# A change to a kernel

A Trainium2 kernel in raw Bass. Each change is traced through the code before it is run; then its result is given, and at the end why.

## The inputs

From the reference program:

~~~python
kernel_name = 'mk_xattn_ffn_d4_seqx_r8_f6d955'
~~~

The reference program's inputs, by name, type and shape:

~~~text
x: float32 [4, 512, 128]
ctx_1024: float32 [4, 32, 128]
mask_Bx1xS2_if1: int32 [4, 1, 32]
mask_BxSxS2_if1: int32 [4, 512, 32]
L0_xattn_Wq: float32 [128, 128]
L0_xattn_Wk: float32 [128, 128]
L0_xattn_Wv: float32 [128, 128]
L0_xattn_Wo: float32 [128, 128]
L0_ffn_gate_w: float32 [128, 8]
L0_ffn_fc_w: float32 [8, 128, 512]
L0_ffn_proj_w: float32 [8, 512, 128]
L1_xattn_Wq: float32 [128, 128]
L1_xattn_bq: float32 [128]
L1_xattn_Wk: float32 [128, 128]
L1_xattn_bk: float32 [128]
L1_xattn_Wv: float32 [128, 128]
L1_xattn_bv: float32 [128]
L1_ffn_Wr: float32 [128, 8]
L1_ffn_br: float32 [8]
L1_ffn_W1: float32 [8, 128, 256]
L1_ffn_b1: float32 [8, 256]
L1_ffn_W2: float32 [8, 256, 128]
L1_ffn_b2: float32 [8, 128]
L2_xattn_Wq: float32 [128, 1024]
L2_xattn_Wkv: float32 [128, 2048]
L2_xattn_Wout: float32 [1024, 128]
L2_xattn_bout: float32 [128]
L2_ffn_w1: float32 [512, 128]
L2_ffn_conv_w: float32 [512, 1, 3]
L2_ffn_conv_b: float32 [512]
L2_ffn_w2: float32 [128, 512]
L3_xattn_Wq: float32 [128, 128]
L3_xattn_bq: float32 [128]
L3_xattn_Wk: float32 [128, 128]
L3_xattn_bk: float32 [128]
L3_xattn_Wv: float32 [128, 128]
L3_xattn_bv: float32 [128]
L3_xattn_Wo: float32 [128, 128]
L3_xattn_bo: float32 [128]
L3_ffn_w_gate: float32 [128, 8]
L3_ffn_w_gate_up: float32 [8, 128, 1024]
L3_ffn_w_down: float32 [8, 512, 128]
~~~

## The kernel

This version passes the check below. Parts that the changes do not touch are left out, as marked.

~~~python
from contextlib import ExitStack
import concourse.bass as bass
from concourse import mybir
F32 = mybir.dt.float32
F32R = mybir.dt.float32r
BF16 = mybir.dt.bfloat16
I32 = mybir.dt.int32
ACT = mybir.ActivationFunctionType
ALU = mybir.AluOpType
AX = mybir.AxisListType
P = 128
B, S, D = 4, 512, 128
# ... lines 13 to 16 left out
TILES = B * S // P
BT = S // P
GROUPS = 2
GT = TILES // GROUPS
GB = B // GROUPS
E, TOPK = 8, 2
# ... lines 23 to 25 left out
NT = (GT * P * TOPK + E * (P - 1)) // P
# ... lines 27 to 55 left out
def build(nc, p0, p1, p3, cols, rows, bias, x, mask0, mask3, fc0, pj0, fc1, pj1, fc3, pj3,
          wkv, wq2, wout2, w1t, w2t, cw, out):
    ctx = ExitStack()
    with ctx:
        def sb(name, shape, dt):
            return ctx.enter_context(nc.sbuf_tensor(name, shape, dt))
        def sem(name):
            return ctx.enter_context(nc.semaphore(name))
# ... lines 64 to 69 left out
        bank = [ctx.enter_context(nc.psum_tensor(f"bank{i}", [P, 512], F32)) for i in range(8)]
# ... lines 71 to 73 left out
        ones_bf = sb("ones_bf", [P, P], BF16)
# ... lines 75 to 138 left out
        gates = sb("gates", [P, TOPK, TILES], F32)
# ... lines 140 to 143 left out
        slot_f = sb("slot_f", [P, TOPK, GT], F32)
        slot_i = sb("slot_i", [P, TOPK, TILES], I32)
# ... lines 146 to 222 left out
        in_w0, in_mask0 = (
            sem(n) for n in ("in_w0", "in_mask0"))
        in_x = [sem(f"in_x{g}") for g in range(GROUPS)]
        in_raw = [sem(f"in_raw{i}") for i in range(RAW)]
        zeroed, const_ready, pool_chain, dve_chain = (
            sem(n) for n in ("zeroed", "const_ready", "pool_chain", "dve_chain"))
        zeros_ready, xn_ready = (
            sem(n) for n in ("zeros_ready", "xn_ready"))
        setup_mm, setup_evac, m_evac, ctx4_ready, mrow_ready = (
            sem(n) for n in ("setup_mm", "setup_evac", "m_evac", "ctx4_ready", "mrow_ready"))
        xt_mm, xt_ready = (
            sem(n) for n in ("xt_mm", "xt_ready"))
        s_mm, s_sub, s_exp, pt_mm, pt_ready = (
            sem(n) for n in ("s_mm", "s_sub", "s_exp", "pt_mm", "pt_ready"))
        o_mm, o_norm, ot_mm, ot_ready, wo_mm, x_added = (
            sem(n) for n in ("o_mm", "o_norm", "ot_mm", "ot_ready", "wo_mm", "x_added"))
        lg_mm, both_ready, rank_mm, routed, dl_ready, ex_ready = (
            sem(n) for n in ("lg_mm", "both_ready", "rank_mm", "routed", "dl_ready", "ex_ready"))
        scattered = [sem(f"scattered{g}") for g in range(GROUPS)]
        y_stored = [sem(f"y_stored{i}") for i in range(RING)]
        gathered = [[sem(f"gathered{g}{k}") for k in range(TOPK)] for g in range(GROUPS)]
        x_loaded = [sem(f"x_loaded{i}") for i in range(RING)]
        w_split = sem("w_split")
        ex_t, ex_xh, ex_xl, ex_up, ex_act = (
            sem(n) for n in ("ex_t", "ex_xh", "ex_xl", "ex_up", "ex_act"))
        ex_ht, ex_hh, ex_hl, ex_dn, ex_y = (
            sem(n) for n in ("ex_ht", "ex_hh", "ex_hl", "ex_dn", "ex_y"))
        stored = sem("stored")
        in_w1, in_w3, in_col, in_row, in_bias, in_rows, in_mask3, in_l2, in_ff2 = (
            sem(n) for n in ("in_w1", "in_w3", "in_col", "in_row", "in_bias", "in_rows", "in_mask3", "in_l2", "in_ff2"))
        s1_mm, s1_evac, s2_mm, s2_evac, s2_act, r_mm, r_evac = (
            sem(n) for n in ("s1_mm", "s1_evac", "s2_mm", "s2_evac", "s2_act", "r_mm", "r_evac"))
        a1_s, a1_sub, a1_exp, a1_p, a1_pt, a1_ptc, a1_o, a1_added = (
            sem(n) for n in ("a1_s", "a1_sub", "a1_exp", "a1_p", "a1_pt", "a1_ptc", "a1_o", "a1_added"))
        x2_n, x2_t, x2_xl, x2_q, x2_m, x2_e, x2_o, x2_ot, x2_otc, x2_y, x2_yc, x2_mm, x2_added = (
            sem(n) for n in ("x2_n", "x2_t", "x2_xl", "x2_q", "x2_m", "x2_e", "x2_o", "x2_ot", "x2_otc", "x2_y", "x2_yc",
                             "x2_mm", "x2_added"))
        fs_sum, fs_mm, fs_ready = (sem(n) for n in ("fs_sum", "fs_mm", "fs_ready"))
        f2_xq, f2_xt, f2_xh, f2_xl, f2_h, f2_z, f2_zq, f2_qt, f2_qtc, f2_dn, f2_added = (
            sem(n) for n in ("f2_xq", "f2_xt", "f2_xh", "f2_xl", "f2_h", "f2_z", "f2_zq", "f2_qt", "f2_qtc",
                             "f2_dn", "f2_added"))
        ex_mul = sem("ex_mul")
        experts_known = sem("experts_known")
# ... lines 266 to 271 stand in the diff
        bias1 = bias_rows[:, 0:E * 256].rearrange("i (e f) -> i e f", e=E)
        bias2 = bias_rows[:, E * 256:].rearrange("i (e f) -> i e f", e=E)
        bias_flat = bias_dram.rearrange("i p c -> i (p c)")
        oT = wkv_s[:, INNER:2 * INNER].rearrange("p (c r) -> p c r", c=IC)
        kq = wkv_s[:, 0:INNER]
        zq = w1_s[:, :].bitcast(BF16).rearrange("p (i f) -> p i f", i=2)
        def y_banks_of(layer):
            return [bank[7]] if layer["up"] > layer["f"] else [bank[7], bank[3]]
        block = ctx.enter_context(nc.Block())
        @block.sync
        def _(sp):
            x_v = x.rearrange("(g t p) d -> g p t d", g=GROUPS, p=P)
            sp.dma_start(X[:, 0:GT, :], x_v[0]).then_inc(in_x[0], 16)
            sp.dma_start(w0[:, :], p0).then_inc(in_w0, 16)
            sp.dma_start(mask0_i[:, :, :], mask0).then_inc(in_mask0, 16)
            sp.dma_start(X[:, GT:TILES, :], x_v[1]).then_inc(in_x[1], 16)
            sp.dma_start(bias_s[:, :], bias).then_inc(in_bias, 16)
            sp.dma_start(col[:, :], cols).then_inc(in_col, 16)
            sp.dma_start(row[:, :], rows).then_inc(in_row, 16)
            sp.dma_start(w1[:, :], p1).then_inc(in_w1, 16)
            sp.dma_start(w3[:, :], p3).then_inc(in_w3, 16)
            def load_weights(n0, matrices):
                for i, (src, width) in enumerate(matrices):
                    n = n0 + i
                    if n >= RAW:
                        sp.wait_ge(w_split, n - RAW + 1)
                    dst = raw[:, n % RAW, 0:width]
                    if src.shape[0] != P:
                        src = src.rearrange("(c p) d -> p c d", p=P)
                        dst = dst.rearrange("p (c d) -> p c d", d=D)
                    sp.dma_start(dst, src).then_inc(in_raw[n % RAW], 16)
            sp.wait_ge(zeros_ready, 1)
            for g in range(GROUPS):
                sp.dma_start(xs_tiles[g].rearrange("t p d -> p t d"),
                             zeros[:, :].unsqueeze(1).broadcast_to([P, NT, D])).then_inc(zeroed, 16)
            load_weights(0, [(w[e], 512) for e in range(E) for w in (fc0, pj0)])
            def experts(layer):
                base = layer * SLOTS
                def load(g, t, s):
                    sp.dma_start(xrow[s][:, :],
                                 xs_tiles[g][bass.ds(t - g * NT, 1)].rearrange("a p d -> p (a d)")).then_inc(x_loaded[s], 16)
                def store(g, t, s):
                    sp.wait_ge(ex_y, t + base + 1)
# ... lines 315 to 322 left out
                sp.wait_ge(scattered[0], 16 * TOPK * GT * (layer + 1))
                if layer:
# ... lines 325 to 330 left out
                while t < SLOTS:
                    ends = [e for e in (NT, NT + LAG, SLOTS) if e > t]
                    rounds = (ends[0] - t) // RING if t % RING == 0 else 0
                    if t == NT:
                        sp.wait_ge(scattered[1], 16 * TOPK * GT * (layer + 1))
# ... lines 336 to 380 left out
        def _(pool):
# ... lines 382 to 387 left out
            pool.sem_inc(zeros_ready, 1)
# ... lines 389 to 392 left out
            pool.memset(ones_bf[:, :], 1.0)
# ... lines 394 to 398 left out
            link(pool.affine_select(out=head_mask[:, :], in_=head_mask[:, :], compare_op=ALU.is_ge, fill=0.0,
                                    base=0, pattern=[[-DK, H]], channel_multiplier=1))
            link(pool.affine_select(out=head_mask[:, :], in_=head_mask[:, :], compare_op=ALU.is_ge, fill=0.0,
                                    base=DK - 1, pattern=[[DK, H]], channel_multiplier=-1))
            link(pool.affine_select(out=chunk_mask[:, :], in_=chunk_mask[:, :], compare_op=ALU.is_ge, fill=0.0,
                                    base=0, pattern=[[-K, HPC]], channel_multiplier=1))
            link(pool.affine_select(out=chunk_mask[:, :], in_=chunk_mask[:, :], compare_op=ALU.is_ge, fill=0.0,
                                    base=K - 1, pattern=[[K, HPC]], channel_multiplier=-1))
            link(pool.affine_select(out=before_bf[:, :], in_=ones_bf[:, :], compare_op=ALU.is_ge, fill=0.0,
                                    base=-1, pattern=[[1, P]], channel_multiplier=-1))
            bm = batch_mask[:, :].rearrange("p (b k) -> p b k", b=B)
            link(pool.affine_select(out=bm, in_=bm, compare_op=ALU.is_ge, fill=0.0,
                                    base=0, pattern=[[-K, B], [0, K]], channel_multiplier=1))
            link(pool.affine_select(out=bm, in_=bm, compare_op=ALU.is_ge, fill=0.0,
                                    base=K - 1, pattern=[[K, B], [0, K]], channel_multiplier=-1))
            link(pool.affine_select(out=late[:, :], in_=late[:, :], compare_op=ALU.is_ge, fill=0.0,
                                    base=-K, pattern=[[0, 1]], channel_multiplier=1))
            pool.iota(expert_i[:, :], [[-1, E]], base=E, channel_multiplier=0)
            pool.iota(tile_i[:, :, :], [[1, NT], [0, E]], base=0, channel_multiplier=0).then_inc(const_ready, 1)
            pool.wait_ge(const_ready, 1)
            pool.tensor_copy(prefer[:, :], expert_i[:, :])
            pool.tensor_copy(tile_no[:, :, :], tile_i[:, :, :])
            pool.tensor_copy(ident_bf[:, :], ident[:, :])
            for scan in (inc_a[:, :], inc_b[:, :], ahead_a[:, :, :, :], ahead_b[:, :, :, :]):
                ins = pool.memset(scan, 0.0)
            link(ins)
            pool.sem_inc(const_ready, 1)
            def split(n0, matrices):
                for i, dst in enumerate(matrices):
                    n = n0 + i
                    src = raw[:, n % RAW, 0:dst.shape[2]]
                    pool.wait_ge(in_raw[n % RAW], 16 * (n // RAW + 1))
                    link(pool.tensor_copy(dst[:, 0, :], src))
                    pool.tensor_tensor(dst[:, 1, :], src, dst[:, 0, :].bitcast(F32),
                                       ALU.subtract).then_inc(w_split, 1)
            def scatter(r):
                g = r % GROUPS
                if r == 0:
                    pool.wait_ge(zeroed, 16 * GROUPS)
                pool.wait_ge(routed, r + 1)
                for k in range(TOPK):
                    for j in range(GT):
                        t = g * GT + j
# ... lines 442 to 447 stand in the diff
                    pool.wait_ge(y_stored[i], 16 * (m // GROUPS * uses(SLOTS, i) + uses((g + 1) * NT, i)))
                for k, dst in enumerate((XNR[:, g * GT:(g + 1) * GT, :], YG[g][:, :, :])):
                    for j in range(GT):
                        t = g * GT + j
                        pool.indirect_dma_start(
                            out=dst[:, j, :], out_offset=None, in_=ys_dram[g],
                            in_offset=bass.IndirectOffsetOnAxis(ap=slot_i[:, k, t:t + 1], axis=0)).then_inc(gathered[g][k], 16)
            split(0, [w[:, e, :, :] for e in range(E) for w in (WA, WB)])
            w1_halves = [WC[:, e, :, c:c + 256] for e in range(E) for c in (0, 256)]
            split(N_W1, w1_halves[:-RAW])
            scatter(0)
            scatter(1)
            split(N_W3 - RAW, w1_halves[-RAW:])
            link(pool.memset(score_rows[:, :, :], 0.0))
            pool.affine_select(out=score_rows[:, :, :].rearrange("p b (h k) -> p (b h) k", h=H),
                               in_=score_rows[:, :, :].rearrange("p b (h k) -> p (b h) k", h=H),
                               compare_op=ALU.not_equal, fill=1.0, base=-PARTS, pattern=[[0, B * H], [-1, K]],
                               channel_multiplier=1).then_inc(sel_ready, 1)
            gather(0)
            gather(1)
            scatter(2)
            scatter(3)
            gather(2)
            gather(3)
            pool.wait_ge(ex_dn, 2 * SLOTS)
            split(N_W3, [WC[:, e, :, :] for e in range(E)])
            pool.wait_ge(x2_added, 1)
            split(N_D3, [WB[:, e, :, :] for e in range(E)])
            pool.wait_ge(f2_added, TILES)
            split(N_U3, [WA[:, e, :, :] for e in range(E)])
            scatter(4)
            scatter(5)
            gather(4)
            gather(5)
        @block.scalar
        def _(act):
            def evac_xt(n, batches=range(B)):
                for q in batches:
                    act.wait_ge(xt_mm, turn_of(n, q) + 1)
                    act.activation(XT[:, q * BT:(q + 1) * BT, :], bank[4 + q][:, :].rearrange("p (t c) -> p t c", c=P),
                                   ACT.Copy).then_inc(xt_ready, 1)
            def setup(i):
# ... lines 490 to 510 left out
            def experts(layer):
                L = MOE[layer]
                f = L["f"]
                nc_f = f // P
                base = layer * SLOTS
# ... lines 516 to 625 left out
        def _(dve):
# ... lines 627 to 666 left out
            def mask_row():
                dve.wait_ge(in_mask0, 16)
                dve.tensor_scalar(mrow, mask0_i[:, :, :].unsqueeze(2).broadcast_to([1, B, H, K]),
# ... lines 670 to 678 left out
            def keys(i):
# ... lines 680 to 683 left out
                else:
# ... lines 685 to 687 left out
                    dve.tensor_copy(bq_cols[:, :, :].rearrange("p a b -> p (a b)")[:, 0::B + 1], bq3.broadcast_to([P, B]))
                    link(dve.tensor_scalar(kT[:, :, :], kps, bk3, None, ALU.add))
                for b in range(B):
                    dve.tensor_tensor(kbd[:, b, :, :], kT[:, b, :].unsqueeze(1).broadcast_to([P, H, K]),
                                      head_mask[:, :].unsqueeze(2).broadcast_to([P, H, K]), ALU.mult).then_inc(setup_evac, 1)
# ... lines 693 to 696 left out
            def values(i):
                dve.wait_ge(setup_mm, (i + 1) * (B + 2))
                for b in range(B):
                    v = bank[3][:, b * P:(b + 1) * P].rearrange("p (c h d) -> p c h d", c=HC, h=HPC)
                    dve.tensor_tensor(VB[:, b, :, 0:HPC * DK].rearrange("p c (h d) -> p c h d", h=HPC), v,
                                      chunk_mask[:, :].unsqueeze(1).unsqueeze(3).broadcast_to([P, HC, HPC, DK]), ALU.mult)
                    ins = dve.tensor_copy(VB[:, b, :, HPC * DK:VW], chunk_mask[:, :].unsqueeze(1).broadcast_to([P, HC, HPC]))
                ins.then_inc(setup_evac, 1)
            def attention(a):
                for s in range(TILES + 6):
                    if s < TILES:
# ... lines 708 to 710 left out
                        dve.tensor_tensor(PR[:, s % 2, :].rearrange("p (h k) -> p h k", h=H), sc,
                                          smax[:, s % 2, :].unsqueeze(2).broadcast_to([P, H, K]),
# ... lines 713 to 723 left out
                    if 0 <= j < TILES:
# ... lines 725 to 727 left out
                        dve.tensor_tensor(ON[:, j % 2, :].rearrange("p (c h d) -> p c h d", c=HC, h=HPC),
                                          o[:, :, 0:HPC * DK].rearrange("p c (h d) -> p c h d", h=HPC),
                                          rsum[:, j % 2, :].rearrange("p (c h) -> p c h", c=HC).unsqueeze(3)
                                          .broadcast_to([P, HC, HPC, DK]), ALU.mult).then_inc(o_norm, 1)
# ... lines 732 to 740 left out
            def router(layer, g):
                r = layer * GROUPS + g
# ... lines 743 to 746 left out
                if layer == 1:
                    link(dve.tensor_tensor(lg[:, :, :], logits, br_all[:, :].unsqueeze(1).broadcast_to(flat), ALU.add))
                else:
                    link(dve.tensor_copy(lg[:, :, :], logits))
                pref = prefer[:, :].unsqueeze(1).broadcast_to(flat)
                def first_of_max(src, mx, onehot):
                    link(dve.tensor_reduce(mx[:, :], src, AX.X, ALU.max))
                    link(dve.tensor_tensor(cand[:, :, :], src, mx[:, :].unsqueeze(2).broadcast_to(flat), ALU.is_equal))
                    link(dve.tensor_tensor(cand[:, :, :], cand[:, :, :], pref, ALU.mult))
                    link(dve.tensor_reduce(c1[:, :], cand[:, :, :], AX.X, ALU.max))
                    link(dve.tensor_tensor(onehot[:, :, :], cand[:, :, :], c1[:, :].unsqueeze(2).broadcast_to(flat),
# ... lines 758 to 768 left out
                dve.tensor_tensor(dl[:, :, :], lg[:, :, :], m1[:, :].unsqueeze(2).broadcast_to(flat), ALU.subtract)
                dve.tensor_tensor(de[:, :], m2[:, :], m1[:, :], ALU.subtract).then_inc(dl_ready, 1)
                dve.wait_ge(rank_mm, r + 1)
                rank, count = bank[2 * g + 1][:, 0:GT * E], bank[2 * g + 1][:, GT * E:(GT + 1) * E]
                link(dve.tensor_scalar(cnt[:, :], count, 1.0 / P, (P - 1) / P - 0.5 + 0.5 / P, ALU.mult, ALU.add))
# ... lines 774 to 780 left out
                link(dve.tensor_tensor(place[:, :, :], rank.rearrange("p (t e) -> p t e", e=E),
                                       start_f[:, :].unsqueeze(1).broadcast_to(flat), ALU.add))
# ... lines 783 to 787 left out
                link(dve.tensor_tensor(le[:, :, :], tile_no[:, :, :],
                                       inc_a[0:1, PAD:].unsqueeze(1).broadcast_to(tiles), ALU.is_ge))
# ... lines 790 to 802 left out
            def experts(layer):
                L = MOE[layer]
                f = L["f"]
                nc_f = f // P
                base = layer * SLOTS
# ... lines 808 to 819 left out
                def y_copy(t, s, turn):
                    if layer or not isinstance(turn, int) or turn:
                        dve.wait_ge(y_stored[s], 16 * (layer * uses(SLOTS, s)) + 16 * turn)
# ... lines 823 to 851 left out
            def combine(m):
                g = m % GROUPS
                for k, src in enumerate((XNR[:, g * GT:(g + 1) * GT, :], YG[g][:, :, :])):
# ... lines 855 to 859 left out
                    if k < TOPK - 1:
# ... lines 861 to 863 left out
            def setup1():
                dve.wait_ge(in_col, 16)
                dve.wait_ge(s1_mm, 1)
                dve.tensor_scalar(kT[:, :, :], bank[6][:, 0:P].rearrange("p (b k) -> p b k", b=B), bk1, None,
                                  ALU.add).then_inc(s1_evac, 1)
# ... lines 869 to 873 left out
                dve.sem_inc(s1_evac, 1)
            def attention1_softmax(g):
# ... lines 876 to 880 left out
                link(dve.tensor_tensor(PR[:, 1, columns].rearrange("p (b t k) -> p b t k", b=GB, t=BT),
                                       bank[0][:, columns].rearrange("p (b t k) -> p b t k", b=GB, t=BT),
                                       r1[:, g * GB:(g + 1) * GB, :].unsqueeze(2).broadcast_to([P, GB, BT, K]), ALU.add))
                link(dve.tensor_reduce(top, pr, AX.X, ALU.max))
                dve.tensor_tensor(sc, pr, top.unsqueeze(2).broadcast_to([P, GT, K]), ALU.subtract).then_inc(a1_sub, 1)
# ... lines 886 to 890 left out
                dve.tensor_tensor(pr, sc, total.unsqueeze(2).broadcast_to([P, GT, K]), ALU.mult).then_inc(a1_p, 1)
            def attention1_add(g):
                batches = range(g * GB, (g + 1) * GB)
                for b in batches:
                    dve.wait_ge(a1_o, b + 1)
                    xv = X[:, b * BT:(b + 1) * BT, :]
                    dve.tensor_tensor(xv, xv, bank[4 + b][:, :].rearrange("p (t d) -> p t d", d=D),
                                      ALU.add).then_inc(a1_added, 1)
                dve.wait_ge(a1_added, batches[-1] + 1)
# ... lines 900 to 905 left out
            def quantise_x(first, count):
                def of_batches(a):
                    return a.rearrange("p (b t) d -> p b t d", b=B)[:, :, first:first + count, :]
                tiles = [b * BT + i for b in range(B) for i in range(first, first + count)]
# ... lines 910 to 926 left out
                for j, t in enumerate(tiles):
                    dve.tensor_scalar(XQ[:, t, :], XQ[:, t, :], ROUND, qinv[:, j:j + 1], ALU.subtract, ALU.mult).then_inc(f2_xq, 1)
            def xattn2():
# ... lines 930 to 945 left out
                link(dve.tensor_tensor(e16[:, :, :], e16[:, :, :],
                                       sum16[:, :].unsqueeze(1).broadcast_to([P, 2, HL]), ALU.mult))
# ... lines 948 to 950 left out
                dve.tensor_tensor(heads(attn2[:, :]), heads(vall[:, :]),
                                  s16[:, :].unsqueeze(2).broadcast_to([P, HL, DL]), ALU.mult)
                link(dve.tensor_tensor(heads(kq), heads(vsum[:, :]),
                                       e16[:, 1, :].unsqueeze(2).broadcast_to([P, HL, DL]), ALU.mult))
                dve.tensor_tensor(attn2[:, :], attn2[:, :], kq, ALU.add).then_inc(x2_o, 1)
                for b in range(B):
                    t = b * BT
                    dve.tensor_tensor(X[:, t + 1:t + BT, :], X[:, t + 1:t + BT, :],
                                      U[:, b, :].unsqueeze(1).broadcast_to([P, BT - 1, D]), ALU.add)
# ... lines 960 to 992 left out
            def ffn2():
# ... lines 994 to 1015 left out
                def add(p):
                    dve.wait_ge(f2_dn, p + 1)
                    for i in (2 * p, 2 * p + 1):
                        dve.scalar_tensor_tensor(out=X[:, i, :], in0=bank[7][:, i % 2 * D:(i % 2 + 1) * D], scalar=zinv[:, i:i + 1],
                                                 in1=X[:, i, :], op0=ALU.mult, op1=ALU.add).then_inc(f2_added, 1)
# ... lines 1021 to 1026 left out
                for p in range(TILES // 2 + 2):
# ... lines 1028 to 1037 left out
                    if p >= 3:
                        dve.wait_ge(f2_added, 2 * p - 4)
                        pair_stats(p - 3)
                dve.wait_ge(f2_added, TILES)
# ... lines 1042 to 1051 left out
            dve.tensor_copy(ctx4[:, :, :, :], ctxT.rearrange("p (b k) -> p b k", b=B).unsqueeze(2)
                            .broadcast_to([P, B, HPC, K])).then_inc(ctx4_ready, 1)
            dve.wait_ge(in_x[1], 16)
            for t in half(1):
                ins = dve.bn_stats(stats[:, t, :], X[:, t, :])
            link(ins)
            ln_aggregate(everything)
            mask_row()
            ln_rstd(TILES)
            ln_scale(everything, XNR[:, :, :], xn_ready)
            values(0)
            split_biases()
            attention(0)
            dve.wait_ge(const_ready, 2)
            for g in range(GROUPS):
                router(0, g)
            setup1()
            experts(0)
            XN0, XN1 = XNR[:, 0:GT, :], XNR[:, GT:TILES, :]
            combine(0)
            layer_norm(half(0), XN0, xn_ready)
            weight_sums()
            attention1_softmax(0)
            combine(1)
            attention1_add(0)
            layer_norm(everything, XNR[:, :, :], xn_ready)
            router(1, 0)
            attention1_softmax(1)
            attention1_add(1)
            layer_norm(half(1), XN1, xn_ready)
            router(1, 1)
            experts(1)
            combine(GROUPS)
            keys(1)
            mean_value()
            masked_result()
            dve.wait_ge(s2_evac, 2)
            split_taps()
            combine(GROUPS + 1)
            xattn2()
            ffn2()
            attention(1)
            for g in range(GROUPS):
                router(2, g)
            experts(2)
            for g in range(GROUPS):
# ... lines 1098 to 1103 stand in the diff
                ev = i * (B + 1)
                for b in range(B):
                    batch_keys = kbd[:, b, :, :].rearrange("p h k -> p (h k)")
                    pe.wait_ge(setup_evac, ev + b + 1)
                    if b >= 2:
                        pe.wait_ge(m_evac, i * B + b - 1)
                    pe.matmul(bank[1 + b % 2][:, :], wq, batch_keys, start=True, stop=True).then_inc(setup_mm, 1)
                    if i:
                        ins = pe.matmul(bank[4][0:B, :], bq_cols[:, b, :], batch_keys, start=(b == 0), stop=(b == B - 1))
                        if b == B - 1:
                            ins.then_inc(r_mm, 1)
                pe.wait_ge(ctx4_ready, 1)
                for b in range(B):
                    dst = bank[3][:, b * P:(b + 1) * P]
                    ins = pe.matmul(dst, ctx4[:, b, :, :].rearrange("p h k -> p (h k)"), wv, start=True, stop=(i == 0))
                    if i:
                        ins = pe.matmul(dst, ones_row[:, :], bv3, start=False, stop=True)
                ins.then_inc(setup_mm, 1)
            def setup1():
                pe.wait_ge(in_w1, 16)
                pe.wait_ge(in_col, 16)
                pe.wait_ge(in_row, 16)
                pe.matmul(bank[6][:, 0:P], wk1, ctxT, start=True, stop=True).then_inc(s1_mm, 1)
                pe.wait_ge(s1_evac, 1)
                keys = kT[:, :, :].rearrange("p b k -> p (b k)")
                pe.matmul(bank[4][:, 0:P], wq1, keys, start=True, stop=True).then_inc(s1_mm, 1)
                pe.matmul(bank[5][:, 0:P], bq1.broadcast_to([P, P]), keys, start=True, stop=True)
                pe.matmul(bank[5][:, P:P + E], ones_row[:, :], br1, start=True, stop=True).then_inc(s1_mm, 1)
                for b in range(B):
                    dst = bank[7][0:K, b * D:(b + 1) * D]
                    pe.matmul(dst, ctxT[:, b * K:(b + 1) * K], wv1, start=True, stop=False)
                    ins = pe.matmul(dst, ones_row[:, 0:K], bv1, start=False, stop=True)
                ins.then_inc(s1_mm, 1)
            def attention1_scores(n, g):
                if g == 1:
                    pe.wait_ge(fs_read, 1)
                for j in range(g * GT, (g + 1) * GT):
                    b = j // BT
                    pe.wait_ge(xt_ready, turn_of(n, b) + 1)
                    ins = pe.matmul(bank[0][:, j * K:(j + 1) * K], XT[:, j, :], M1[:, b, :], start=True, stop=True)
                ins.then_inc(a1_s, 1)
            def attention1_values(g):
# ... lines 1146 to 1178 left out
            def masked_result():
                pe.wait_ge(s2_evac, 1)
                for b in range(B):
                    dst = bank[5][:, b * D:(b + 1) * D]
                    pe.matmul(dst, ident[:, b * K:b * K + 1].broadcast_to([P, P]), vo[:, :], start=True, stop=False)
# ... lines 1184 to 1212 left out
            def taps():
                pe.wait_ge(in_ff2, 64)
                for j in range(TAPS):
                    ins = pe.matmul(bank[1 + j][:, :], ident[0:TAPS, j:j + 1].broadcast_to([TAPS, P]), cw_s[:, :],
                                    start=True, stop=True)
                ins.then_inc(fs_taps, 1)
            def means():
                pe.wait_ge(fs_sum, 1)
                pe.matmul(bank[0][:, GT * K:GT * K + 2], ones_f[:, :], wmean[:, 0, 0:2], start=True, stop=True).then_inc(fs_mm, 1)
            def ffn2():
                def turn_x(b):
                    if b:
                        pe.wait_ge(f2_xl, b)
                    pe.wait_ge(f2_xq, TILES - B + b + 1)
                    for j in range(BT):
                        ins = pe.transpose(bank[6][:, j * P:(j + 1) * P], XQ[:, b * BT + j, :], ident[:, :])
                    ins.then_inc(f2_xt, 1)
                def up(i):
                    b, at = i // BT, i % BT * P
                    pe.wait_ge(f2_xl, b + 1)
                    if i >= 4:
                        pe.wait_ge(f2_z, i - 3)
                    dst = bank[i % 4][:, :]
                    for j in range(TAPS):
                        for k, (v, w) in enumerate(((xqh, w1c_h), (xqh, w1c_l), (xql, w1c_h))):
                            pe.matmul(dst, v[:, b % 2, at + j:at + j + P], w[:, j, :], start=(j == 0 and k == 0), stop=False)
                    pe.matmul(dst, ones_bf[0:PARTS, :], cb[:, :], start=False, stop=True).then_inc(f2_h, 1)
                def turn(i):
                    pe.wait_ge(f2_zq, i + 1)
                    if i >= 2:
                        pe.wait_ge(f2_qtc, i - 1)
                    zb = bank[4 + i % 2][:, 0:F2 // 2].bitcast(BF16)
                    for c in range(F2C):
                        ins = pe.transpose(zb[:, c * P:(c + 1) * P], zq[:, i % 2, c * P:(c + 1) * P], ident_bf[:, :])
                    ins.then_inc(f2_qt, 1)
                def down(p):
                    if p:
                        pe.wait_ge(f2_added, 2 * p)
                    for i in (2 * p, 2 * p + 1):
                        pe.wait_ge(f2_qtc, i + 1)
                        for c in range(F2C):
                            ins = pe.matmul(bank[7][:, i % 2 * D:(i % 2 + 1) * D], zqT[:, i % 2, c, :], w2q[:, c, :],
                                            start=(c == 0), stop=(c == F2C - 1))
# ... lines 1256 to 1261 stand in the diff
                        turn_x(p // 2 + 1)
                    if p < TILES // 2:
                        up(2 * p)
                    if p >= 2:
                        down(p - 2)
                    if p < TILES // 2:
                        up(2 * p + 1)
                    if 1 <= p <= TILES // 2:
                        turn(2 * p - 2)
                        turn(2 * p - 1)
            def transposes(n, batches=range(B)):
                for q in batches:
                    for j in range(BT):
                        pe.wait_ge(xn_ready, turn_of(n, q) * BT + j + 1)
                        ins = pe.transpose(bank[4 + q][:, j * P:(j + 1) * P], XNR[:, q * BT + j, :], ident[:, :])
                    ins.then_inc(xt_mm, 1)
            def attention(a, n):
                def tokens_out(q):
                    pe.wait_ge(xt_ready, turn_of(n, q) + 1)
                def scores(s):
                    b = s // BT
                    tokens_out(b)
                    if s >= 2:
                        pe.wait_ge(s_sub, a * TILES + s - 1)
                    pe.matmul(bank[s % 2][:, :], XT[:, s, :], M[:, b, :], start=True, stop=False)
                    if a == 0:
                        ins = pe.matmul(bank[s % 2][:, :], ones_row_bf[:, :], mrow[:, b, :, :].rearrange("p h k -> p (h k)"),
                                        start=False, stop=True)
                    else:
                        ins = pe.matmul(bank[s % 2][:, :], mfill[:, s * P:(s + 1) * P], score_rows[:, b, :], start=False, stop=True)
# ... lines 1292 to 1297 stand in the diff
                        pe.wait_ge(setup_evac, (a + 1) * (B + 1))
                    if 0 <= j < TILES:
                        pe.wait_ge(s_exp, a * TILES + j + 1)
                        if j >= 2:
                            pe.wait_ge(pt_ready, a * TILES + j - 1)
                        for c in range(HC):
                            ins = pe.transpose(bank[2 + j % 2][:, c * P:(c + 1) * P], PR[:, j % 2, c * P:(c + 1) * P], ident[:, :])
                        ins.then_inc(pt_mm, 1)
                    j = s - 2
                    if 0 <= j < TILES:
                        b = j // BT
                        pe.wait_ge(pt_ready, a * TILES + j + 1)
                        if j < 2:
                            tokens_out(j)
                        else:
                            pe.wait_ge(o_norm, a * TILES + j - 1)
                        for c in range(HC):
                            ins = pe.matmul(bank[4 + j % 2][:, c * VW:(c + 1) * VW], PT[:, j % 2, c, :], VB[:, b, c, :],
                                            start=True, stop=True)
                        ins.then_inc(o_mm, 1)
                    if s + 1 < TILES:
                        scores(s + 1)
                    j = s - 3
                    if 0 <= j < TILES:
                        pe.wait_ge(o_norm, a * TILES + j + 1)
                        if j:
                            pe.wait_ge(ot_ready, a * TILES + j)
                        else:
                            tokens_out(2)
                        pe.transpose(bank[6][:, 0:P], ON[:, j % 2, :], ident[:, :]).then_inc(ot_mm, 1)
                    j = s - 4
                    if 0 <= j < TILES:
                        pe.wait_ge(ot_ready, a * TILES + j + 1)
                        if j:
                            pe.wait_ge(x_added, a * TILES + j)
                        else:
                            tokens_out(3)
                        if a == 0:
                            ins = pe.matmul(bank[7][:, 0:D], OT[:, j % 2, :], wo0, start=True, stop=True)
                        else:
                            pe.matmul(bank[7][:, 0:D], OT[:, j % 2, :], wo3, start=True, stop=False)
                            ins = pe.matmul(bank[7][:, 0:D], ones_bf[0:PARTS, :], bo_rows[:, :], start=False, stop=True)
                        ins.then_inc(wo_mm, 1)
# ... lines 1341 to 1347 left out
            def ranks(layer, g):
                pe.wait_ge(both_ready, layer * GROUPS + g + 1)
                rank, count = bank[2 * g + 1][:, 0:GT * E], bank[2 * g + 1][:, GT * E:(GT + 1) * E]
                pe.matmul(rank, before_bf[:, :], both[:, g, :, :].rearrange("p t e -> p (t e)"), start=True, stop=False)
                pe.matmul(rank, ones_bf[:, :], ahead_a[:, g, PAD - 1:-1, :].rearrange("p t e -> p (t e)"),
                          start=False, stop=True)
                pe.matmul(count, ones_bf[:, :], ahead_a[:, g, PAD + GT - 1, :], start=True, stop=True).then_inc(rank_mm, 1)
            def router(layer, n, gate_w):
                for g in range(GROUPS):
                    logits(n, g, gate_w)
                for g in range(GROUPS):
                    ranks(layer, g)
            def experts(layer, up, dn):
                L = MOE[layer]
                f, fu = L["f"], L["up"]
                nc_f = f // P
                base = layer * SLOTS
                y_banks = y_banks_of(L)
                def tr_x(t, s4, turn):
                    pe.wait_ge(x_loaded[s4], 16 * (layer * uses(SLOTS, s4)) + 16 * (turn + 1))
                    if layer or not isinstance(t, int) or t:
                        pe.wait_ge(ex_xl, t + base)
                    pe.transpose(bank[6][:, 0:P], xrow[s4][:, :], ident[:, :]).then_inc(ex_t, 1)
                def up_mm(t, s, e, waited=False):
                    if not waited:
                        pe.wait_ge(ex_xl, t + base + 1)
                    for k in range(fu // f):
                        wh, wl = (up[k][:, bass.ds(e, 1), i, 0:f].rearrange("p a f -> p (a f)") for i in range(2))
                        dst = bank[2 * k + s][:, 0:f]
                        pe.matmul(dst, xh[s][:, :], wh, start=True, stop=False)
                        pe.matmul(dst, xh[s][:, :], wl, start=False, stop=False)
                        ins = pe.matmul(dst, xl[s][:, :], wh, start=False, stop=not L["bias"])
                        if L["bias"]:
                            ins = pe.matmul(dst, ones_bf[0:PARTS, :], bias1[:, bass.ds(e, 1), :].rearrange("p a f -> p (a f)"),
                                            start=False, stop=True)
                    ins.then_inc(ex_up, 1)
                def tr_h(t, s):
                    if fu > f:
                        pe.wait_ge(ex_mul, t + 1)
                    else:
                        pe.wait_ge(ex_act, t + base + 1)
                    for c in range(nc_f):
                        ins = pe.transpose(bank[4 + s][:, c * P:(c + 1) * P], hb[s][:, c * P:(c + 1) * P], ident[:, :])
                    ins.then_inc(ex_ht, 1)
                def dn_mm(t, s, e):
                    pe.wait_ge(ex_hl, t + base + 1)
                    if layer or not isinstance(t, int) or t >= len(y_banks):
                        pe.wait_ge(ex_y, t + (base + 1 - len(y_banks)))
                    y = y_banks[s % len(y_banks)][:, 0:2 * D]
                    for c in range(nc_f):
                        w = dn[:, bass.ds(e, 1), :, c * P:(c + 1) * P].rearrange("p a k d -> p (a k) d")
                        pe.matmul(y, hh[s][:, c, :], w, start=(c == 0), stop=False, skip_group_check=True)
                        ins = pe.matmul(y, hl[s][:, c, :], w, start=False, stop=(c == nc_f - 1), skip_group_check=True)
                    if L["bias"]:
                        ins = pe.matmul(y[:, 0:D], ones_bf[0:PARTS, :], bias2[:, bass.ds(e, 1), :].rearrange("p a f -> p (a f)"),
                                        start=False, stop=True, skip_group_check=True)
                    ins.then_inc(ex_dn, 1)
                def experts_of(t, count):
                    _, values = nc.values_load_multi_w_load_instructions(
                        eid_i[0:1, bass.ds(t, count)], engines=[mybir.EngineType.PE], min_val=0, max_val=E - 1,
# ... lines 1408 to 1413 stand in the diff
                up_mm(0, 0, e0)
                tr_x(2, 2, 0)
                up_mm(1, 1, e1)
                tr_h(0, 0)
                def step(i, u, ids):
                    t = RING * i + u
                    tr_x(t + 3, (u + 3) % RING, i + (u + 3) // RING)
                    up_mm(t + 2, u % 2, ids[u + 2], waited=True)
                    tr_h(t + 1, (u + 1) % 2)
                    dn_mm(t, u % 2, ids[u])
                ids = experts_of(0, RING + 2)
                for u in range(RING):
                    step(0, u, ids)
                with pe.Fori(1, ROUNDS) as i:
                    ids = experts_of(RING * i, RING + 2)
                    for u in range(RING):
                        step(i, u, ids)
                ids = experts_of(ROUNDS * RING, SLOTS - ROUNDS * RING)
                for u in range(STEPS % RING):
                    step(ROUNDS, u, ids)
                up_mm(SLOTS - 1, (SLOTS - 1) % 2, ids[-1])
                tr_h(SLOTS - 2, (SLOTS - 2) % 2)
                dn_mm(SLOTS - 3, (SLOTS - 3) % 2, ids[-3])
                tr_h(SLOTS - 1, (SLOTS - 1) % 2)
                dn_mm(SLOTS - 2, (SLOTS - 2) % 2, ids[-2])
                dn_mm(SLOTS - 1, (SLOTS - 1) % 2, ids[-1])
            pe.wait_ge(const_ready, 1)
            pe.wait_ge(in_w0, 16)
            keys(wk0)
            setup(0, wq0, wv0)
            transposes(0)
            pe.wait_ge(mrow_ready, 1)
            attention(0, 0)
            router(0, 1, gate0)
            setup1()
            pe.wait_ge(w_split, 2 * E)
            experts(0, [WA], WB)
            taps()
            pe.wait_ge(s1_evac, 2)
            transposes(2, range(GB))
            means()
            attention1_scores(2, 0)
            attention1_values(0)
            logits(3, 0, gate1)
            transposes(2, range(GB, B))
            ranks(1, 0)
            attention1_scores(2, 1)
            attention1_values(1)
            logits(3, 1, gate1)
            ranks(1, 1)
            pe.wait_ge(in_rows, 32)
            pe.wait_ge(w_split, 4 * E)
            experts(1, [WC[:, :, :, 0:256]], WC[:, :, :, 256:512])
            pe.wait_ge(in_w3, 16)
            keys(wk3)
            setup2()
            masked_result()
# ... lines 1471 to 1476 stand in the diff
            attention(1, 4)
            router(2, 5, gate3)
            pe.wait_ge(w_split, 7 * E)
            experts(2, [WC, WA], WB)
def kernel(**inputs):
    import numpy as _np
    import concourse.bacc as _bacc
    from concourse import mybir as _mybir
    from concourse.bass_utils import run_bass_kernel_spmd as _run
    a = {k: _np.asarray(v) for k, v in inputs.items()}
    ctxT = a["ctx_1024"].reshape(-1, 128).T
    columns = [a[k][:, None] for k in ("L1_xattn_bq", "L1_xattn_bk", "L3_xattn_bq", "L3_xattn_bk")]
    arrays = {
        "p0": _np.concatenate([ctxT, a["L0_xattn_Wk"].T, a["L0_xattn_Wq"], a["L0_xattn_Wv"].T, a["L0_xattn_Wo"].T,
                               a["L0_ffn_gate_w"]], axis=1),
        "p1": _np.concatenate([a["L1_xattn_Wk"].T, a["L1_xattn_Wq"], a["L1_xattn_Wv"].T, a["L1_ffn_Wr"]], axis=1),
        "p3": _np.concatenate([a["L3_xattn_Wk"], a["L3_xattn_Wq"].T, a["L3_xattn_Wv"], a["L3_xattn_Wo"],
                               a["L3_ffn_w_gate"]], axis=1),
        "cols": _np.concatenate(columns, axis=1),
        "rows": _np.concatenate([a["L1_xattn_bv"], a["L3_xattn_bv"], a["L2_xattn_bout"],
                                 a["L1_ffn_br"]])[None],
        "bias": _np.concatenate([a["L1_ffn_b1"].reshape(-1), a["L1_ffn_b2"].reshape(-1),
                                 a["L2_ffn_conv_b"], a["L3_xattn_bo"]]).reshape(128, -1),
        "x": a["x"].reshape(-1, 128),
        "mask0": a["mask_Bx1xS2_if1"].reshape(1, 4, 32),
        "mask3": a["mask_BxSxS2_if1"].reshape(-1, 32).T,
        "fc0": a["L0_ffn_fc_w"],
        "pj0": a["L0_ffn_proj_w"],
        "fc1": a["L1_ffn_W1"],
        "pj1": a["L1_ffn_W2"],
        "fc3": a["L3_ffn_w_gate_up"],
        "pj3": a["L3_ffn_w_down"],
        "wkv": a["L2_xattn_Wkv"],
        "wq2": a["L2_xattn_Wq"],
        "wout2": a["L2_xattn_Wout"],
        "w1t": a["L2_ffn_w1"].T,
        "w2t": a["L2_ffn_w2"].T,
        "cw": a["L2_ffn_conv_w"][:, 0, :].T,
    }
    nc = _bacc.Bacc("TRN2", target_bir_lowering=False, num_devices=1)
    args, maps = [], {}
    for name, v in arrays.items():
# ... lines 1519 to 1525 left out
~~~

## The check

Each version is built for the chip and then run in the instruction-level simulator with its race detector on. The run must end, and the outputs must be finite and agree with the reference within bounds. A version can fail by a data race, a semaphore race, a deadlock, NaN or inf, wrong values, a read of memory that it has not written, or a refusal by the build. The simulator fills memory that was never written with NaN and refuses most reads of bytes that still belong to an earlier tile.

## Change 1, to the kernel above

~~~diff
--- before.py
+++ after.py
@@ -266,6 +266,7 @@
         bias_split, bias_out, rows_out, in_key_rows, sel_ready, fs_read, fs_taps = (
             sem(n) for n in ("bias_split", "bias_out", "rows_out", "in_key_rows", "sel_ready", "fs_read", "fs_taps"))
         combined = sem("combined")
+        scatter_half = sem("scatter_half")
         N_W1, N_W3 = 2 * E, 4 * E
         N_D3, N_U3 = N_W3 + E, N_W3 + 2 * E
         mask3_i = XNR[0:PARTS + K, :, :].rearrange("p t d -> p (t d)").bitcast(I32)
@@ -442,6 +443,8 @@
                         pool.indirect_dma_start(
                             out=xs_dram[g], out_offset=bass.IndirectOffsetOnAxis(ap=slot_i[:, k, t:t + 1], axis=0),
                             in_=XNR[:, t, :], in_offset=None).then_inc(scattered[g], 16)
+                    if k == 0 and r in (0, 4):
+                        pool.sem_inc(scatter_half, 1)
             def gather(m):
                 g = m % GROUPS
                 for i in range(RING):
@@ -1098,6 +1101,10 @@
                 combine(2 * GROUPS + g)
         @block.tensor
         def _(pe):
+            def warm(count):
+                for _ in range(count):
+                    pe.matmul(bank[7][:, :], ones_bf[:, :], ones_bf[:, :].unsqueeze(1).broadcast_to([P, 4, P]),
+                              start=True, stop=True)
             def keys(wk):
                 pe.matmul(bank[0][:, 0:P], wk, ctxT, start=True, stop=True).then_inc(setup_mm, 1)
             def setup(i, wq, wv):
@@ -1256,6 +1263,8 @@
                     ins.then_inc(f2_dn, 1)
                 pe.wait_ge(fs_ready, 1)
                 pe.wait_ge(const_ready, 2)
+                pe.wait_ge(f2_xq, TILES - B)
+                warm(30)
                 turn_x(0)
                 for p in range(TILES // 2 + 2):
                     if p % 2 == 0 and p // 2 + 1 < B:
@@ -1292,6 +1301,8 @@
                     ins.then_inc(s_mm, 1)
                 pe.wait_ge(m_evac, (a + 1) * B)
                 scores(0)
+                tokens_out(3)
+                warm(18)
                 for s in range(TILES + 5):
                     j = s - 1
                     if j == 0:
@@ -1408,6 +1419,13 @@
                         skip_runtime_bounds_check_because="the numbers are clamped where they are made", bass_reorder=False)
                     return values
                 pe.wait_ge(experts_known, GROUPS * (layer + 1))
+                if layer != 1:
+                    pe.wait_ge(scatter_half, layer // 2 + 1)
+                if layer == 0:
+                    pe.wait_ge(s1_evac, 2)
+                if layer == 1:
+                    pe.wait_ge(a1_added, B)
+                warm(20)
                 e0, e1 = experts_of(0, 2)
                 tr_x(0, 0, 0)
                 tr_x(1, 1, 0)
@@ -1471,6 +1489,8 @@
             setup(1, wq3, wv3)
             xattn2()
             ffn2()
+            pe.wait_ge(f2_added, TILES)
+            warm(20)
             transposes(4)
             pe.wait_ge(in_key_rows, 16)
             pe.wait_ge(mrow_ready, 2)
~~~

### Trace

1. The hunks in order.
 - A new semaphore `scatter_half`.
 - In Pool's `scatter(r)`, `pool.sem_inc(scatter_half, 1)` after the k = 0 scatters of r = 0 and r = 4.
 - On PE, a helper `warm(count)`: matmuls into all of `bank[7]`, with both operands read from `ones_bf`.
 - In PE `ffn2`, before `turn_x(0)`: a wait `f2_xq >= TILES - B`, then `warm(30)`.
 - In PE `attention`, after `scores(0)`: `tokens_out(3)`, then `warm(18)`.
 - In PE `experts`: waits on `scatter_half` (layers 0 and 2), `s1_evac` (layer 0) and `a1_added` (layer 1), then `warm(20)`.
 - After `ffn2()`: a wait `f2_added >= TILES`, then `warm(20)`.

 Constants: TILES = 16, BT = 4, GROUPS = 2, GT = 8.

2. Legality of the matmul. The stationary operand is `ones_bf` [128,128] bf16. The moving operand is [128,4,128] with a zero step, 512 columns. The output is 512 fp32, which is 2 KiB, one bank. The Trainium skill's PSUM page allows one matmul to fill exactly one bank. Is a 3-D moving operand against a 2-D output accepted? `dn_mm` passes `w` as `p (a k) d`, [128,2,128], against `y` = [128,256], so that form is in use. Both operands are bf16, and the values are 128.0, finite. Both flags are set, so no accumulation group stays open. Every later group in bank 7 begins with its own `start=True` (such as `wo0`, `wo3`, `down` with c == 0, `dn_mm` with c == 0) or is a transpose. The 128.0 cannot be added into anything.

3. Who writes `ones_bf` before the first read? The first warm is in `attention(0, 0)`, earlier than the former PE readers in `ranks`. PE begins with `pe.wait_ge(const_ready, 1)`. Pool does `pool.memset(ones_bf[:, :], 1.0)`, then the linked selects, one of which (`before_bf`) reads `ones_bf`, then the `tile_i` iota with `.then_inc(const_ready, 1)`. The body of `link` is left out; by its use each linked instruction raises a chain that Pool waits on, and several linked selects after the memset stand before the increment. The Trainium skill's GPSIMD page warns that consecutive Pool instructions are no barrier between cores, but each core runs its own share in order, and the increment fires when all cores have finished the iota. The memset is therefore covered. Nothing later in the printed lines writes `ones_bf`.

4. `scatter_half` values. Pool runs scatter(0) to scatter(5). r = 0 gives 1 and r = 4 gives 2. PE waits for `layer // 2 + 1`: 1 in layer 0 and 2 in layer 2, and layer 1 is excluded. Both increments are `sem_inc`s that Pool itself issues in program order, so a wait for 1 can only be met by the first. Could the wait close a cycle? In layer 0, `tr_x(0, 0, 0)` waits on `x_loaded`, and SP loads only after `scattered[0] >= 16 * TOPK * GT`, meaning all 16 scatters of group 0. The new wait asks for issue of half of them, so it requires nothing that PE did not already need. In layer 2, `scattered[0]` at the third threshold needs all of scatter(4) likewise. No data is read on the strength of this semaphore, so an increment before the DMAs land is harmless.

5. `attention` at a = 0. `transposes(0)` writes banks 4 to 7, and ACT evacuates bank 7 as q = 3. `tokens_out(3)` waits `xt_ready >= turn_of(n, 3) + 1`, the same wait that guards the first `wo_mm` write of bank 7. So the warm follows ACT's read. The later `wo_mm` follows in PE order, and matmuls complete in program order by the skill's TensorE page.
 Can the earlier wait deadlock? Its old place was s = 4, after scores 1 to 5. If ACT evacuated q = 3 only after an `exp` of step 1, PE would block before issuing scores(1). ACT's calls are left out. `evac_xt(n, batches=range(B))` loops over all four batches by default and waits only on `xt_mm`, whose four increments PE has issued before attention. As printed, that form needs nothing from the loop. Whether ACT calls it whole is not shown, so a small doubt stays.

6. `attention` at a = 1. Before `transposes(4)` PE now waits `f2_added >= 16`. `down(p)` for p = 0..7 fills bank 7, and DVE's `add(p)` increments once per tile with the instruction that reads the bank, 16 in all. The 20 matmuls follow the last read. Nothing in DVE's 16 increments needs a later PE instruction, because `down(7)` is issued inside `ffn2()`. Then `transposes(4)` rewrites bank 7, ACT evacuates it, and `tokens_out(3)` covers the second `warm(18)`.

7. `experts(0)`. Bank 7 last held `setup1`'s value products, `bank[7][0:K, b * D:(b + 1) * D]`, s1_mm = 4. The new wait is `s1_evac >= 2`. The first increment is the `kT` write. The second is `dve.sem_inc(s1_evac, 1)` at the end of DVE's `setup1`. Lines 869 to 873 between them are left out, yet it is this value that PE later takes as permission to overwrite banks 4 and 5 and start layer 1's scores. DVE calls `setup1()` before `experts(0)`, and PE has already issued all of its `setup1`, so no cycle forms. A bare `sem_inc` does not prove completion of an unlinked DVE read; whether the last evacuation is linked is in the hidden lines. The former guard for bank 7 was DVE reaching `ex_hl`, which also lay after this point.

8. `experts(1)`. `attention1_values` uses bank 4 + b, so bank 7 is b = 3. DVE's addition from it carries the fourth `a1_added`, which the new wait `>= B` = 4 names exactly. DVE issues it in `attention1_add(1)`, before `router(1, 1)`. `experts_known >= 4` lies after that too, so the wait adds no cycle. `logits(3, 1, gate1)` is partly hidden; its transposed tokens must pass through an evacuation into XT before its own matmuls can read them.

9. `experts(2)`. `router(2, 5, gate3)` precedes it, and `experts_known >= 6` depends on DVE having read the ranks. DVE has left `attention(1)` by then, so the last `x_added` read of bank 7 is over. The y bank is bank 7 alone for `up > f`, and its first write comes after the warm in PE order.

10. `ffn2`, the remaining place. `warm(30)` runs once `f2_xq >= 12`, whereas `turn_x(0)` needs 13. `quantise_x(first, count)` increments once per tile over all four batches, which suits a call for tiles 1 to 3 of each batch (12), then one for tile 0 (4). Could DVE at 12 still have the `x2_mm` result unread, and in bank 7? The printed part of `xattn2` adds `U` to tiles `t + 1:t + BT` first, so tile 0 may well come after the 12. The bank of `x2_mm` stands in the hidden PE and DVE lines. `masked_result` uses bank 5, which says nothing of bank 7. If the product is in bank 7, this warm races with DVE's add; if not, bank 7 is idle until `down(0)`, which follows in PE order. No printed line shows a reader here, so this suspicion stays unproved.

11. Weighing. Counts, operand forms, the source of `ones_bf` and the guards of bank 7 hold at attention, at experts layer 1 and after `ffn2`. The riskiest new access is `warm(30)` in `ffn2`, whose new wait is `f2_xq >= 12`; next are the hidden evacuation behind `s1_evac` and ACT's order behind `tokens_out(3)`. None shows a printed conflict, and at the other places a wait, new or already there, covers their bank's last reader. The forecast is a pass, with a bank 7 race as the main alternative.

Verdict before the run: it passes the check (chance of passing: 69 in 100).

### Result

The version passed the check.

## Why change 1 passed

A near version failed with a semaphore race:

~~~text
SemaphoreRace: PE (I-5436) waits for semaphore $140 scattered0 >= 144, which can be met by Pool (I-1130) (incremented it to 16), Pool (I-1133) (incremented it to 32), Pool (I-1136) (incremented it to 48), Pool (I-1139) (incremented it to 64), Pool (I-1142) (incremented it to 80), Pool (I-1145) (incremented it to 96), Pool (I-1148) (incremented it to 112), Pool (I-1151) (incremented it to 128), Pool (I-1154) (incremented it to 144) and also by Pool (I-1151) (incremented it to 128), Pool (I-1154) (incremented it to 144), Pool (I-1157) (incremented it to 160), Pool (I-1160) (incremented it to 176), Pool (I-1163) (incremented it to 192), Pool (I-1166) (incremented it to 208), Pool (I-1169) (incr [cut]
~~~

From that version to this one:

~~~diff
--- before.py
+++ after.py
@@ -267,4 +267,5 @@
             sem(n) for n in ("bias_split", "bias_out", "rows_out", "in_key_rows", "sel_ready", "fs_read", "fs_taps"))
         combined = sem("combined")
+        scatter_half = sem("scatter_half")
         N_W1, N_W3 = 2 * E, 4 * E
         N_D3, N_U3 = N_W3 + E, N_W3 + 2 * E
@@ -443,4 +444,6 @@
                             out=xs_dram[g], out_offset=bass.IndirectOffsetOnAxis(ap=slot_i[:, k, t:t + 1], axis=0),
                             in_=XNR[:, t, :], in_offset=None).then_inc(scattered[g], 16)
+                    if k == 0 and r in (0, 4):
+                        pool.sem_inc(scatter_half, 1)
             def gather(m):
                 g = m % GROUPS
@@ -1418,5 +1421,9 @@
                 pe.wait_ge(experts_known, GROUPS * (layer + 1))
                 if layer != 1:
-                    pe.wait_ge(scattered[0], 16 * TOPK * GT * layer + 16 * 9)
+                    pe.wait_ge(scatter_half, layer // 2 + 1)
+                if layer == 0:
+                    pe.wait_ge(s1_evac, 2)
+                if layer == 1:
+                    pe.wait_ge(a1_added, B)
                 warm(20)
                 e0, e1 = experts_of(0, 2)
~~~

The easiest place to break was the gate that starts the warm-up before `experts` in layers 0 and 2. It has to fire partway through a scatter, and the obvious counter is shared by many DMAs in flight.

The near version waited on `scattered[0]` for `16 * TOPK * GT * layer + 16 * 9`, which is 144 in layer 0. Group 0 raises that semaphore with 16 indirect DMAs of 16 each, 256 in all. The message says PE (I-5436) can be met by one set of increments ending at Pool (I-1154), and also by another set that runs on through I-1157 and later. The Trainium skill's DMA page agrees: DMAs in flight that share a semaphore can fill one another's count, so here a middle value names no one set of finished DMAs.

`pool.sem_inc(scatter_half, 1)` is issued by Pool alone, once at r = 0 and once at r = 4. The waits for `layer // 2 + 1` are 1 and 2, and each is met by one increment. No data rests on it: `tr_x` still waits on `x_loaded`, behind the full `scattered[0]` count on SP.

The new writes of `bank[7]` are held by `s1_evac`, `a1_added >= B` together with the `xt_ready` waits of `logits(3, 1, gate1)`, `tokens_out(3)`, `f2_added >= TILES` and `f2_xq >= TILES - B`, and in `experts(2)` by `experts_known`. For `s1_evac`, `f2_xq` and `experts_known` the deciding lines are left out.

The trace in hindsight. The forecast was right. Step 4 decided it: one issuer, two increments, thresholds 1 and 2, and no data read on the strength of the semaphore.

Step 7 has a false clause: PE "later takes as permission to overwrite banks 4 and 5". That wait stands after `experts(0, [WA], WB)`, whose `tr_h` already rewrites both through `bank[4 + s]`.

Step 10 left a race in `warm(30)` open, step 5 a possible block behind ACT, and step 7 an unlinked read behind `s1_evac`. The passing run reported none of these; the simulator result settles nothing about the chip. Steps 5, 7, 8, 9 and 10 rested partly on left-out lines, and step 3 on the unprinted body of `link`.

To carry over. When a wait is added for a middle point of a stream of DMAs that share one semaphore, check whether one definite set of increments can meet the count. A separate increment in the issuing queue marks the issue point only for work that its engine has not waited for or drained, so check that no data access relies on it for such work.
